# Sorted token rows shrunk to x, id, scale and shift, with the normalised row rebuilt per slot in the expert pass

A Trainium2 kernel in raw Bass, reviewed for correctness before it was run.

## The reference

~~~python
import numpy as np
import jax
import jax.numpy as jnp
def _softmax(x, axis=-1):
    return jax.nn.softmax(x, axis=axis)
def _gelu(x):
    return jax.nn.gelu(x, approximate=True)
def _silu(x):
    return jax.nn.silu(x)
def _sigmoid(x):
    return jax.nn.sigmoid(x)
def _layernorm(x, axis=-1, eps=1e-05):
    m = jnp.mean(x, axis=axis, keepdims=True)
    v = jnp.var(x, axis=axis, keepdims=True)
    return (x - m) / jnp.sqrt(v + eps)
def _scatter_add(tgt, idx, src, axis=0):
    return tgt.at[idx].add(src)
def _segment_sum(src, seg, n):
    return jax.ops.segment_sum(src, seg, n)
kernel_name = 'mk_macaron_d1_jaxref_r8_4f13b4'
def setup_inputs(seed: int=0):
    np.random.seed(seed)
    _w = jnp.asarray
    def _L0_attn_setup():
        import jax, jax.numpy as jnp
        import numpy as np
        E = 128
        H = 16
        D = E // H
        B = 2
        N = 1024
        CHUNK = 128
        LAYER_IDX = 0
        NUM_LAYERS = 12
        EPS = 1e-05
        def _build_slopes(n):
            def po2(m):
                start = 2.0 ** (-2.0 ** (-(np.log2(m) - 3)))
                return [start * start ** i for i in range(m)]
            if np.log2(n).is_integer():
                return po2(n)
            closest = 2 ** int(np.floor(np.log2(n)))
            return po2(closest) + _build_slopes(2 * closest)[0::2][:n - closest]
        def _slope_rate():
            s = np.array(_build_slopes(H), dtype=np.float32)
            s = s * (1.0 - LAYER_IDX / (NUM_LAYERS - 1) + 1e-05)
            return jnp.asarray(s)
        def lightning_attn(q, k, v, s):
            b, h, n, d = q.shape
            nc = n // CHUNK
            idx = jnp.arange(CHUNK, dtype=q.dtype)
            diff = idx[:, None] - idx[None, :]
            mask = jnp.where(diff >= 0, jnp.exp(-s[:, None, None] * diff), 0.0)
            lam_q = jnp.exp(-s[:, None] * (idx + 1.0))
            lam_k = jnp.exp(-s[:, None] * (CHUNK - 1.0 - idx))
            lam_c = jnp.exp(-s * CHUNK)
            def to_chunks(t):
                return t.reshape(b, h, nc, CHUNK, d).transpose(2, 0, 1, 3, 4)
            qc, kc, vc = (to_chunks(q), to_chunks(k), to_chunks(v))
            def step(kv, xs):
                qi, ki, vi = xs
                scores = jnp.einsum('bhid,bhjd->bhij', qi, ki) * mask
                o = jnp.einsum('bhij,bhjd->bhid', scores, vi)
                o = o + lam_q[:, :, None] * jnp.einsum('bhid,bhde->bhie', qi, kv)
                kv = lam_c[:, None, None] * kv + jnp.einsum('bhid,bhie->bhde', ki * lam_k[:, :, None], vi)
                return (kv, o)
            kv0 = jnp.zeros((b, h, d, d), q.dtype)
            _, o = jax.lax.scan(step, kv0, (qc, kc, vc))
            return o.transpose(1, 2, 0, 3, 4).reshape(b, h, n, d)
        key = jax.random.key(seed)
        ks = jax.random.split(key, 8)
        sc = 1.0 / np.sqrt(E)
        return {'x': jax.random.normal(ks[0], (B, N, E), jnp.float32), 'Wq': jax.random.normal(ks[1], (E, E), jnp.float32) * sc, 'Wk': jax.random.normal(ks[2], (E, E), jnp.float32) * sc, 'Wv': jax.random.normal(ks[3], (E, E), jnp.float32) * sc, 'Wo': jax.random.normal(ks[4], (E, E), jnp.float32) * sc, 'gamma': jnp.ones((E,), jnp.float32), 'beta': jnp.zeros((E,), jnp.float32), 'Wg1': jax.random.normal(ks[5], (E, D), jnp.float32) * sc, 'Wg2': jax.random.normal(ks[6], (D, E), jnp.float32) * (1.0 / np.sqrt(D))}
    _L0_attn_in = _L0_attn_setup()
    def _L0_ffn_setup():
        import jax, jax.numpy as jnp
        import numpy as np
        D_MODEL, D_FF, N_EXP = (128, 512, 8)
        key = jax.random.key(seed)
        ks = jax.random.split(key, 8)
        s = lambda fan_in: 1.0 / np.sqrt(fan_in)
        x = jax.random.normal(ks[0], (4, 256, D_MODEL), dtype=jnp.float32)
        Wr = jax.random.uniform(ks[1], (N_EXP, D_MODEL), jnp.float32, -s(D_MODEL), s(D_MODEL))
        br = jax.random.uniform(ks[2], (N_EXP,), jnp.float32, -s(D_MODEL), s(D_MODEL))
        W1 = jax.random.uniform(ks[3], (N_EXP, D_FF, D_MODEL), jnp.float32, -s(D_MODEL), s(D_MODEL))
        b1 = jax.random.uniform(ks[4], (N_EXP, D_FF), jnp.float32, -s(D_MODEL), s(D_MODEL))
        W2 = jax.random.uniform(ks[5], (N_EXP, D_MODEL, D_FF), jnp.float32, -s(D_FF), s(D_FF))
        b2 = jax.random.uniform(ks[6], (N_EXP, D_MODEL), jnp.float32, -s(D_FF), s(D_FF))
        return {'x': x, 'Wr': Wr, 'br': br, 'W1': W1, 'b1': b1, 'W2': W2, 'b2': b2}
    _L0_ffn_in = _L0_ffn_setup()
    _d = {'L0_attn_x': _L0_attn_in['x'], 'L0_attn_Wq': _L0_attn_in['Wq'], 'L0_attn_Wk': _L0_attn_in['Wk'], 'L0_attn_Wv': _L0_attn_in['Wv'], 'L0_attn_Wo': _L0_attn_in['Wo'], 'L0_attn_gamma': _L0_attn_in['gamma'], 'L0_attn_beta': _L0_attn_in['beta'], 'L0_attn_Wg1': _L0_attn_in['Wg1'], 'L0_attn_Wg2': _L0_attn_in['Wg2'], 'L0_ffn_Wr': _L0_ffn_in['Wr'], 'L0_ffn_br': _L0_ffn_in['br'], 'L0_ffn_W1': _L0_ffn_in['W1'], 'L0_ffn_b1': _L0_ffn_in['b1'], 'L0_ffn_W2': _L0_ffn_in['W2'], 'L0_ffn_b2': _L0_ffn_in['b2']}
    _x0 = _d['L0_attn_x']
    _d['L0_attn_x'] = jax.random.normal(jax.random.fold_in(jax.random.key(seed), 1), (4, 1024, 128), dtype=_x0.dtype)
    del _x0
    return _d
def reference(L0_attn_x, L0_attn_Wq, L0_attn_Wk, L0_attn_Wv, L0_attn_Wo, L0_attn_gamma, L0_attn_beta, L0_attn_Wg1, L0_attn_Wg2, L0_ffn_Wr, L0_ffn_br, L0_ffn_W1, L0_ffn_b1, L0_ffn_W2, L0_ffn_b2):
    def _L0_attn_ref(x, Wq, Wk, Wv, Wo, gamma, beta, Wg1, Wg2):
        import jax, jax.numpy as jnp
        import numpy as np
        E = 128
        H = 16
        D = E // H
        B = 2
        N = 1024
        CHUNK = 128
        LAYER_IDX = 0
        NUM_LAYERS = 12
        EPS = 1e-05
        def _build_slopes(n):
            def po2(m):
                start = 2.0 ** (-2.0 ** (-(np.log2(m) - 3)))
                return [start * start ** i for i in range(m)]
            if np.log2(n).is_integer():
                return po2(n)
            closest = 2 ** int(np.floor(np.log2(n)))
            return po2(closest) + _build_slopes(2 * closest)[0::2][:n - closest]
        def _slope_rate():
            s = np.array(_build_slopes(H), dtype=np.float32)
            s = s * (1.0 - LAYER_IDX / (NUM_LAYERS - 1) + 1e-05)
            return jnp.asarray(s)
        def lightning_attn(q, k, v, s):
            b, h, n, d = q.shape
            nc = n // CHUNK
            idx = jnp.arange(CHUNK, dtype=q.dtype)
            diff = idx[:, None] - idx[None, :]
            mask = jnp.where(diff >= 0, jnp.exp(-s[:, None, None] * diff), 0.0)
            lam_q = jnp.exp(-s[:, None] * (idx + 1.0))
            lam_k = jnp.exp(-s[:, None] * (CHUNK - 1.0 - idx))
            lam_c = jnp.exp(-s * CHUNK)
            def to_chunks(t):
                return t.reshape(b, h, nc, CHUNK, d).transpose(2, 0, 1, 3, 4)
            qc, kc, vc = (to_chunks(q), to_chunks(k), to_chunks(v))
            def step(kv, xs):
                qi, ki, vi = xs
                scores = jnp.einsum('bhid,bhjd->bhij', qi, ki) * mask
                o = jnp.einsum('bhij,bhjd->bhid', scores, vi)
                o = o + lam_q[:, :, None] * jnp.einsum('bhid,bhde->bhie', qi, kv)
                kv = lam_c[:, None, None] * kv + jnp.einsum('bhid,bhie->bhde', ki * lam_k[:, :, None], vi)
                return (kv, o)
            kv0 = jnp.zeros((b, h, d, d), q.dtype)
            _, o = jax.lax.scan(step, kv0, (qc, kc, vc))
            return o.transpose(1, 2, 0, 3, 4).reshape(b, h, n, d)
        b, n, e = x.shape
        s = _slope_rate()
        silu = jax.nn.silu
        q = silu(x @ Wq)
        k = silu(x @ Wk)
        v = silu(x @ Wv)
        split = lambda t: t.reshape(b, n, H, D).transpose(0, 2, 1, 3)
        o = lightning_attn(split(q), split(k), split(v), s)
        o = o.transpose(0, 2, 1, 3).reshape(b, n, e)
        mu = jnp.mean(o, axis=-1, keepdims=True)
        var = jnp.var(o, axis=-1, keepdims=True)
        o = (o - mu) * jax.lax.rsqrt(var + EPS) * gamma + beta
        gate = jax.nn.sigmoid(x @ Wg1 @ Wg2)
        return o * gate @ Wo
    def _L0_ffn_ref(x, Wr, br, W1, b1, W2, b2):
        import jax, jax.numpy as jnp
        import numpy as np
        D_MODEL, D_FF, N_EXP = (128, 512, 8)
        B, S, D = x.shape
        xf = x.reshape(-1, D)
        logits = xf @ Wr.T + br
        expert_idx = jnp.argmax(logits, axis=-1)
        h = jax.nn.relu(jnp.einsum('td,efd->etf', xf, W1) + b1[:, None, :])
        y = jnp.einsum('etf,edf->etd', h, W2) + b2[:, None, :]
        out = y[expert_idx, jnp.arange(xf.shape[0])]
        return out.reshape(B, S, D)
    x = L0_attn_x
    x = x + 0.5 * _L0_ffn_ref(_layernorm(x, axis=-1), L0_ffn_Wr, L0_ffn_br, L0_ffn_W1, L0_ffn_b1, L0_ffn_W2, L0_ffn_b2)
    x = x + _L0_attn_ref(_layernorm(x, axis=-1), L0_attn_Wq, L0_attn_Wk, L0_attn_Wv, L0_attn_Wo, L0_attn_gamma, L0_attn_beta, L0_attn_Wg1, L0_attn_Wg2)
    x = x + 0.5 * _L0_ffn_ref(_layernorm(x, axis=-1), L0_ffn_Wr, L0_ffn_br, L0_ffn_W1, L0_ffn_b1, L0_ffn_W2, L0_ffn_b2)
    return x
_drawn_inputs = setup_inputs
def setup_inputs(seed=0):
    import zlib
    import numpy as np
    out = dict(_drawn_inputs(seed))
    spreads = {'L0_attn_gamma': (1.0, 0.2), 'L0_attn_beta': (0.0, 0.1)}
    factors = {'L0_ffn_b1': 2.772}
    for name, (base, spread) in spreads.items():
        noise = np.random.default_rng([zlib.crc32(name.encode()), seed]).standard_normal(out[name].shape)
        drawn = base * np.exp(spread * noise) if base else spread * noise
        out[name] = jnp.asarray(drawn.astype(out[name].dtype))
    for name, factor in factors.items():
        out[name] = (out[name] * factor).astype(out[name].dtype)
    return out
~~~

## The kernel before

This version passed the check below.

Parts that the change does not touch are left out, as marked.

~~~python
from collections import namedtuple
from contextlib import ExitStack
import numpy as np
import concourse.bass as bass
from concourse import mybir
F32 = mybir.dt.float32
BF16 = mybir.dt.bfloat16
I32 = mybir.dt.int32
ALU = mybir.AluOpType
ACT = mybir.ActivationFunctionType
AX_X = mybir.AxisListType.X
P = 128
BATCH, SEQ, D = 4, 1024, 128
STEPS = SEQ // P
TOKEN_TILES = BATCH * STEPS
EXPERTS, FF = 8, 512
FB = FF // P
GROUPS = 2
GROUP_STEPS = STEPS // GROUPS
GROUP_TILES = TOKEN_TILES // GROUPS
SLOT_TILES = GROUP_TILES + EXPERTS - 1
LAYER_TILES = GROUPS * SLOT_TILES
LAYERS = 2
UNITS = LAYERS * GROUPS
NO_TOKEN = BATCH * SEQ
HEADS = 16
HD = D // HEADS
PAIRS = HEADS // 2
UH = HD * HD
UW = HEADS * UH
EPS = 1e-5
ROW = 272
ID_AT = 2 * D
RING = 24
W1_BUFS = 4
LOAD_SEMS = 8
SCATTER_SEMS = 12
ROUND = 1.5 * 2.0 ** 23
RSQRT_MAGIC = float(0x5F3759DF + 0x00800000)
ROOT_3_8 = float(np.sqrt(3 / 8))
CONST = {}
_at = 0
for _name, _width in (("ident", P), ("carry_mask", P), ("decay_q", P), ("decay_k", P), ("decay_c", 1),
                      ("upper", P), ("ones", P), ("not_first", EXPERTS * GROUP_TILES),
                      ("prefer", EXPERTS), ("slot_tile", SLOT_TILES), ("token", TOKEN_TILES)):
    CONST[_name] = (_at, _width)
    _at += _width
CONST_W = _at
Step = namedtuple("Step", "n par")
BIAS_W = FF + D
# ... lines 51 to 61 left out
        self.eng.wait_ge(self.sem, self.k)
def build(nc, x, w1t, bias, w2t, wrt, br, wqkv, wg1t, wg2, wo, gamma, beta, decay, const, out):
    with ExitStack() as ctx:
        def sb(name, shape, dt=F32):
            return ctx.enter_context(nc.sbuf_tensor(name, shape, dt))
        def pb(name, shape=(P, 512)):
            return ctx.enter_context(nc.psum_tensor(name, list(shape), F32))
        def sem(name):
            return ctx.enter_context(nc.semaphore(name))
        slots_in = [nc.dram_tensor(f"slots_in{u}", (SLOT_TILES * P, ROW), F32, kind="Internal").ap() for u in range(UNITS)]
        x1 = nc.dram_tensor("x1", (BATCH * SEQ, D), F32, kind="Internal").ap()
        rows = sb("rows", [P, TOKEN_TILES * ROW])
        ring = sb("ring", [P, RING * ROW])
        w1_ring = [sb(f"w1_ring{i}", [P, FF]) for i in range(W1_BUFS)]
        w2_sb = sb("w2_sb", [P, EXPERTS * FF])
        b1_rows = sb("b1_rows", [EXPERTS, FF])
        b1_t = sb("b1_t", [P, EXPERTS * FB])
        b2_sb = sb("b2_sb", [P, EXPERTS * D])
        b1_cur = [sb(f"b1_cur{i}", [P, FB]) for i in range(2)]
        slot_xT = [sb(f"slot_xT{i}", [P, P]) for i in range(2)]
        hT_a, hT_b = ([sb(f"hT_{h}{i}", [P, 2 * P]) for i in range(2)] for h in "ab")
        fill = sb("fill", [P, ROW])
        decay_sb = sb("decay_sb", [P, HEADS * P])
        const_sb = sb("const_sb", [P, CONST_W])
        wr_sb = sb("wr_sb", [P, EXPERTS])
        br_sb = sb("br_sb", [P, EXPERTS])
# ... lines 88 to 121 left out
        ended = logits[0:1, 0:SLOT_TILES * EXPERTS]
        slot_of_f = sb("slot_of_f", [P, GROUP_TILES])
        owner_f = sb("owner_f", [1, SLOT_TILES])
        owner_ff = sb("owner_ff", [1, LAYER_TILES], I32)
        owner_d = sb("owner_d", [1, LAYER_TILES], I32)
        owner_fb = sb("owner_fb", [1, LAYER_TILES], I32)
        slot_of = [sb(f"slot_of{u}", [P, GROUP_TILES], I32) for u in range(UNITS)]
        AHEAD, OUTPUT, ROUTED = 0, BATCH, 2 * BATCH
        LN_W = max(3 * BATCH, GROUP_TILES)
        st = sb("st", [P, LN_W, 6])
        mean2, var, yy, tt, uu = (sb(n, [P, LN_W]) for n in ("mean2", "var", "yy", "tt", "uu"))
        rstd = [sb(f"rstd{i}", [P, LN_W]) for i in range(2)]
        shift = [sb(f"shift{i}", [P, LN_W]) for i in range(2)]
        bank = [pb(f"bank{i}") for i in range(8)]
        def cst(name, rows_=P):
            a, w = CONST[name]
            return const_sb[0:rows_, a:a + w]
        ident = cst("ident")
        onehot = cst("upper")
        per_batch = lambda ap, w=D: ap.rearrange("p (b d) -> p b d", b=BATCH)
        rows_v = rows[:, :].rearrange("p (t w) -> p t w", w=ROW)
        row_of = lambda t: rows[:, t * ROW:(t + 1) * ROW]
        x_of = lambda t: rows[:, t * ROW:t * ROW + D]
        n_of = lambda t: rows[:, t * ROW + D:t * ROW + 2 * D]
        x_of_step = lambda s: rows_v[:, s * BATCH:(s + 1) * BATCH, 0:D]
        in_ring = lambda G, lo=0, hi=ROW: ring[:, G % RING * ROW + lo:G % RING * ROW + hi]
        ids_in_ring = lambda G: in_ring(G, ID_AT, ID_AT + 1).bitcast(I32)
        x_loaded = [sem(f"x_loaded{c}") for c in range(STEPS)]
        const_loaded, decay_loaded = sem("const_loaded"), sem("decay_loaded")
        router_loaded, attn_w_loaded = sem("router_loaded"), sem("attn_w_loaded")
        w2_loaded, b1_loaded, b2_loaded = sem("w2_loaded"), sem("b1_loaded"), sem("b2_loaded")
        fill_ready, ids_ready = sem("fill_ready"), sem("ids_ready")
        slots_filled = [sem(f"slots_filled{u}") for u in range(UNITS)]
        bf_ready, wg_ready, wg_copied = sem("bf_ready"), sem("wg_ready"), sem("wg_copied")
        by_unit = lambda name: [sem(f"{name}{u}") for u in range(UNITS)]
        rnT_ready, rnT_copied, rows_kept = sem("rnT_ready"), sem("rnT_copied"), sem("rows_kept")
        logits_ready, logits_added = sem("logits_ready"), sem("logits_added")
        logits_added0 = [sem(f"logits_added0_{g}") for g in range(GROUPS)]
        ln_chain0 = [sem(f"ln_chain0_{g}") for g in range(GROUPS)]
        route_chain, onehot_ready, counts_ready, counts_read, slots_known, owners_known = (
            by_unit("route_chain"), by_unit("onehot_ready"), by_unit("counts_ready"), by_unit("counts_read"),
            by_unit("slots_known"), by_unit("owners_known"))
        rows_sorted = by_unit("rows_sorted")
        slot_loaded = [sem(f"slot_loaded{r}") for r in range(LOAD_SEMS)]
        scattered = [sem(f"scattered{r}") for r in range(SCATTER_SEMS)]
        w1_loaded = [sem(f"w1_loaded{r}") for r in range(W1_BUFS)]
        xT_ready, xT_copied, b1_copied = sem("xT_ready"), sem("xT_copied"), sem("b1_copied")
        up_a, up_b, relu_a, relu_b = sem("up_a"), sem("up_b"), sem("relu_a"), sem("relu_b")
        down_done, biased, y_done = sem("down_done"), sem("biased"), sem("y_done")
        ln_chain, ln_ready, xn_done, xnT_ready, xnT_copied = (
            sem("ln_chain"), sem("ln_ready"), sem("xn_done"), sem("xnT_ready"), sem("xnT_copied"))
        qkv_ready, qkv_done, gate_ready, gate_done = sem("qkv_ready"), sem("qkv_done"), sem("gate_ready"), sem("gate_done")
        outer_done, kd_done, qT_ready, qdT_done = sem("outer_done"), sem("kd_done"), sem("qT_ready"), sem("qdT_done")
        state_ready, qS_done, o_in_done = sem("state_ready"), sem("qS_done"), sem("o_in_done")
        inter_ready, o_done, delta_ready, delta_copied, carry_done = (
            sem("inter_ready"), sem("o_done"), sem("delta_ready"), sem("delta_copied"), sem("carry_done"))
        on_done, onT_ready, onT_copied, gated, wo_ready, res_done = (
            sem("on_done"), sem("onT_ready"), sem("onT_copied"), sem("gated"),
            sem("wo_ready"), sem("res_done"))
# ... lines 181 to 184 left out
        TURNS = range(-1, STEPS)
        ln_turn = lambda k: max(k + 1, 0)
        EARLY_SCATTERS = 6
        ROUTE_TURN = GROUP_STEPS - 1 + 3
        xT_bank, bank_a, bank_b, y_bank = bank[0], bank[1], bank[2], bank[6]
        counts_bank = bank[5]
        router_bank = [bank[4], bank[7]]
        SMALL = 11
# ... lines 193 to 207 left out
        def _(sp):
# ... lines 209 to 212 left out
            def fill_slots(u):
                sp.dma_start(slots_in[u].rearrange("(p t) w -> p t w", p=P),
                             fill[:, :].unsqueeze(1).to_broadcast([P, SLOT_TILES, ROW])).then_inc(slots_filled[u], 16)
            sp.wait_ge(fill_ready, 3)
            fill_slots(0)
            fill_slots(1)
            def load_slot(G):
                u = unit_of(G)
                if first_of_unit(G):
                    sp.wait_ge(rows_sorted[u], 16 * GROUP_TILES)
                if G >= RING:
                    wait_scattered(sp, G - RING)
                at = (G - u * SLOT_TILES) * P
                sp.dma_start(in_ring(G), slots_in[u][at:at + P, :]).then_inc(slot_loaded[G % LOAD_SEMS], 16)
            def load_w1(G):
                if first_of_unit(G):
# ... lines 229 to 235 left out
            SLOTS_AHEAD, W1_AHEAD, X1_AT = 6, 3, 32
            def loads(first, end, hooks):
                for G in range(first - SLOTS_AHEAD, end):
                    if G in hooks:
                        hooks[G]()
                    if G + SLOTS_AHEAD < end:
                        load_slot(G + SLOTS_AHEAD)
                    if first <= G + W1_AHEAD < end:
                        load_w1(G + W1_AHEAD)
            def first_group_back():
# ... lines 246 to 252 left out
            for c in range(GROUP_STEPS, STEPS):
                load_x1(c)
            fill_slots(2)
            fill_slots(3)
            loads(LAYER_TILES, LAYERS * LAYER_TILES, {})
            for G in range(LAYERS * LAYER_TILES - SCATTER_SEMS, LAYERS * LAYER_TILES):
                wait_scattered(sp, G)
        @block.gpsimd
        def _(pool):
            pool.memset(fill[:, 0:ID_AT], 0.0).then_inc(fill_ready, 1)
            pool.memset(fill[:, ID_AT + 1:ROW], 0.0).then_inc(fill_ready, 1)
            pool.memset(fill[:, ID_AT:ID_AT + 1].bitcast(I32), NO_TOKEN).then_inc(fill_ready, 1)
            pool.memset(rows_v[:, :, ID_AT + 1:ROW], 0.0).then_inc(ids_ready, 1)
            pool.memset(carry[:, :], 0.0).then_inc(carry_done, 1)
            def sort_rows(u):
                pool.wait_ge(rows_kept, (u + 1) * GROUP_STEPS)
                pool.wait_ge(ids_ready, 2)
                pool.wait_ge(slots_known[u], 1)
                pool.wait_ge(slots_filled[u], 16)
                for t in range(GROUP_TILES):
                    pool.indirect_dma_start(
                        slots_in[u], bass.IndirectOffsetOnAxis(ap=slot_of[u][:, t:t + 1], axis=0),
                        row_of(u % GROUPS * GROUP_TILES + t), None).then_inc(rows_sorted[u], 16)
            def scatter(first, end):
                for G in range(first, end):
                    pool.wait_ge(y_done, G + 1)
                    if G >= SCATTER_SEMS:
                        wait_scattered(pool, G - SCATTER_SEMS)
                    pool.indirect_dma_start(
                        x1 if layer_of(G) == 0 else out, bass.IndirectOffsetOnAxis(ap=ids_in_ring(G), axis=0),
                        in_ring(G, 0, D), None, bounds_check=NO_TOKEN - 1,
                        oob_is_err=False).then_inc(scattered[G % SCATTER_SEMS], 16)
            def decay_keys(n):
                pool.wait_ge(qkv_done, BATCH * (n + 1))
                wait(pool, delta_ready, n - 1)
                pool.tensor_tensor(per_batch(kd[n % 2][:, :]),
                                   qkv[n % 2][:, :].rearrange("p (b w) -> p b w", b=BATCH)[:, :, D:2 * D],
                                   cst("decay_k").unsqueeze(1).to_broadcast([P, BATCH, D]), ALU.mult).then_inc(kd_done, 1)
            def update_carry(n):
                pool.wait_ge(delta_copied, n + 1)
                pool.tensor_tensor(per_batch(carry_new[:, :]), per_batch(carry_new[:, :]),
                                   cst("carry_mask").unsqueeze(1).to_broadcast([P, BATCH, D]),
                                   ALU.mult).then_inc(delta_masked, 1)
                pool.wait_ge(delta_masked, n + 1)
                pool.wait_ge(carry_aged, n + 1)
                pool.tensor_tensor(carry[:, :], carry[:, :], carry_new[:, :], ALU.add).then_inc(carry_done, 1)
            def outer_products(n):
                pool.wait_ge(qkv_done, BATCH * (n + 1))
                wait(pool, state_ready, PAIRS * (n - 1))
                for h in range(2):
                    if n > 0 or h > 0:
# ... lines 304 to 320 left out
        def _(act):
# ... lines 322 to 337 left out
            def normalise(dst, src, par, col, done):
                for b in range(BATCH):
                    nc.scalar.activation(dst[:, b * D:(b + 1) * D], src(b), ACT.Identity,
                                         bias=shift[par][:, col + b:col + b + 1],
                                         scale=rstd[par][:, col + b:col + b + 1]).then_inc(done, 1)
            def route_copy(r, par, src):
                act.wait_ge(rnT_ready, r + 1)
                wait(act, logits_ready, r - 1)
                nc.scalar.activation(rnT[par][:, :], src[:, :], ACT.Copy).then_inc(rnT_copied, 1)
            def expert_pass(l, between):
                base, end = l * LAYER_TILES, (l + 1) * LAYER_TILES
                def copy_xT(G):
                    act.wait_ge(xT_ready, G + 1)
                    wait(act, up_b, G - 1)
                    nc.scalar.activation(slot_xT[G % 2][:, :], xT_bank[:, 0:P], ACT.Copy).then_inc(xT_copied, 1)
                def copy_b1(G):
                    if first_of_unit(G):
# ... lines 355 to 357 left out
                    wait(act, relu_a, G - 1)
                    nc.scalar.activation(b1_cur[G % 2][:, :], b1_t[:, bass.ds(e, FB)], ACT.Copy).then_inc(b1_copied, 1)
                def relu_first(G):
                    act.wait_ge(up_a, G + 1)
                    act.wait_ge(b1_copied, G + 1)
                    wait(act, down_done, G - 1)
                    for f in range(2):
# ... lines 365 to 375 left out
            def attn_front(s):
                act.wait_ge(xnT_ready, s.n + 1)
                wait(act, gate_ready, s.n - 1)
                nc.scalar.activation(xnT[s.par][:, :], bank[5][:, :], ACT.Copy).then_inc(xnT_copied, 1)
                if s.n >= 2:
                    age_carry(s.n - 2)
# ... lines 382 to 398 left out
                normalise(o_n, lambda b: o_all[:, b * D:(b + 1) * D], k % 2, OUTPUT, on_done)
            def output_copy(k):
                act.wait_ge(onT_ready, k)
                wait(act, gated, k - 1)
                nc.scalar.activation(o_nT[:, :], bank[3][:, :], ACT.Identity, bias=gb_sb[:, 1:2],
                                     scale=gb_sb[:, 0:1]).then_inc(onT_copied, 1)
            def normalise_routed(k):
                act.wait_ge(ln_ready, ln_turn(k) + 1)
                for b in range(BATCH):
                    t, col = (k - 2) * BATCH + b, ROUTED + b
                    last = nc.scalar.activation(n_of(t), x_of(t), ACT.Identity,
                                                bias=shift[k % 2][:, col:col + 1], scale=rstd[k % 2][:, col:col + 1])
                last.then_inc(rows_kept, 1)
            def age_carry(k):
                act.wait_ge(delta_ready, k + 1)
                act.wait_ge(carry_done, k + 1)
                act.wait_ge(inter_ready, k + 1)
                nc.scalar.activation(carry[:, :], carry[:, :], ACT.Copy, scale=cst("decay_c")).then_inc(carry_aged, 1)
                nc.scalar.activation(carry_new[:, :], bank[6][:, :], ACT.Copy).then_inc(delta_copied, 1)
            def normalise_ahead(n, par, col):
                wait(act, xnT_ready, n)
                normalise(xn, lambda b: x_of(n * BATCH + b), par, col, xn_done)
            def first_ahead(n):
                act.wait_ge(ln_ready, 1)
                normalise_ahead(n, 0, n * BATCH)
# ... lines 424 to 441 left out
            def normalise_step(r):
                for b in range(BATCH):
                    t, col = r * BATCH + b, (r - GROUP_STEPS) * BATCH + b
                    last = nc.scalar.activation(n_of(t), x_of(t), ACT.Identity, bias=shift[1][:, col:col + 1],
                                                scale=rstd[1][:, col:col + 1])
                last.then_inc(rows_kept, 1)
            act.wait_ge(table_loaded, 1)
            for r in range(GROUP_STEPS):
                route_copy(r, r % 2, bank[r % 2])
            act.wait_ge(ln_chain0[1], SMALL + 2)
            act.wait_ge(rows_kept, GROUP_STEPS)
            normalise_step(GROUP_STEPS)
            for r in range(GROUP_STEPS, STEPS):
# ... lines 455 to 459 left out
            nc.scalar.activation(b1_t[:, :].rearrange("p (e f) -> p f e", f=FB),
                                 bank[7][:, D:D + EXPERTS * FB].rearrange("p (f e) -> p f e", f=FB),
                                 ACT.Copy).then_inc(wg_copied, 1)
            act.wait_ge(wg_copied, 1)
            expert_pass(0, {41: lambda: first_ahead(0), 44: lambda: first_ahead(1)})
# ... lines 465 to 473 left out
        def _(dve):
            def tile_stats(col, src, tiles=BATCH):
                for b in range(tiles):
                    last = nc.vector.bn_stats(st[:, col + b, :], src(b))
                return last
            def small(i, lo, hi, par, chain, base, ready):
                c = slice(lo, hi)
                stt = nc.vector.scalar_tensor_tensor
                dve.wait_ge(chain, base + i + 1)
                if i == 0:
                    nc.vector.tensor_tensor(mean2[:, c], st[:, c, 1], st[:, c, 4], ALU.add)
# ... lines 485 to 495 left out
                elif i == 5:
                    ins = stt(out=uu[:, c], in0=tt[:, c], scalar=-0.5 / 4, in1=var[:, c], op0=ALU.mult, op1=ALU.mult)
                elif i == 6:
                    ins = stt(out=yy[:, c], in0=uu[:, c], scalar=1.5, in1=yy[:, c], op0=ALU.add, op1=ALU.mult)
                elif i == 8:
                    ins = stt(out=uu[:, c], in0=tt[:, c], scalar=ROOT_3_8 / 4, in1=var[:, c], op0=ALU.mult, op1=ALU.mult)
                elif i == 9:
                    ins = stt(out=tt[:, c], in0=uu[:, c], scalar=-10 / 8 / ROOT_3_8, in1=uu[:, c], op0=ALU.add, op1=ALU.mult)
                elif i == 10:
                    ins = stt(out=rstd[par][:, c], in0=tt[:, c], scalar=15 / 8, in1=yy[:, c], op0=ALU.add, op1=ALU.mult)
                else:
                    stt(out=shift[par][:, c], in0=mean2[:, c], scalar=-0.5, in1=rstd[par][:, c],
                        op0=ALU.mult, op1=ALU.mult).then_inc(ready, 1)
                    return
                ins.then_inc(chain, 1)
            def route_stats(g):
                for c in range(GROUP_STEPS):
                    r = g * GROUP_STEPS + c
                    dve.wait_ge(x_loaded[r], 16)
                    last = tile_stats(c * BATCH, lambda b: x_of(r * BATCH + b))
                last.then_inc(ln_chain0[g], 1)
                for i in range(SMALL + 1):
                    small(i, 0, GROUP_TILES, g, ln_chain0[g], 0, ln_chain0[g])
            def normalise_first_group():
                dve.wait_ge(ln_chain0[0], SMALL + 2)
                for t in range(GROUP_TILES):
                    ins = nc.vector.tensor_scalar(n_of(t), x_of(t), rstd[0][:, t:t + 1],
                                                  shift[0][:, t:t + 1], ALU.mult, ALU.add)
                    if t % BATCH == BATCH - 1:
                        ins.then_inc(rows_kept, 1)
            def add_router_bias(at, src, tiles, added):
                n = tiles * EXPERTS
                nc.vector.tensor_tensor(
                    logits[:, bass.ds(at, n)].rearrange("p (b e) -> p b e", e=EXPERTS),
                    src[:, 0:n].rearrange("p (b e) -> p b e", e=EXPERTS),
                    br_sb[:, :].unsqueeze(1).to_broadcast([P, tiles, EXPERTS]), ALU.add).then_inc(added, 1)
            chains = [Chain(dve, route_chain[u]) for u in range(UNITS)]
            n_counts = GROUP_TILES * EXPERTS
            by_tile = lambda t: t.rearrange("p (i e) -> p i e", e=EXPERTS)
            as_tile = lambda t: t[:, :].rearrange("p (e i) -> p i e", e=EXPERTS)
            by_expert = lambda t: t[:, :].rearrange("p (e i) -> p e i", e=EXPERTS)
            def route_choose(u):
                chain, g, n = chains[u], u % GROUPS, n_counts
                if u < GROUPS:
                    dve.wait_ge(logits_added0[g], 1)
                else:
# ... lines 542 to 564 left out
            def route_place(u):
# ... lines 566 to 569 left out
                chain.link(nc.vector.scalar_tensor_tensor(out=by_expert(place), in0=base_e[:, :].unsqueeze(2).to_broadcast(
                    [P, EXPERTS, GROUP_TILES]), scalar=float(P), in1=by_expert(place), op0=ALU.mult, op1=ALU.add))
                chain.link(nc.vector.tensor_tensor(place[:, :], place[:, :], onehot, ALU.mult))
                chain.link(nc.vector.tensor_reduce(slot_of_f[:, :], as_tile(place), AX_X, ALU.add))
                nc.vector.tensor_copy(slot_of[u][:, :], slot_of_f[:, :]).then_inc(slots_known[u], 1)
            def route_owners(u):
                chain, g = chains[u], u % GROUPS
                part = slice(g * SLOT_TILES, (g + 1) * SLOT_TILES)
                ended_v = ended.rearrange("p (j e) -> p j e", e=EXPERTS)
                chain.link(nc.vector.tensor_tensor(ended_v, ends_e[0:1, :].unsqueeze(1).to_broadcast([1, SLOT_TILES, EXPERTS]),
                                                   cst("slot_tile", 1).unsqueeze(2).to_broadcast([1, SLOT_TILES, EXPERTS]),
                                                   ALU.is_le))
                chain.link(nc.vector.tensor_reduce(owner_f[:, :], ended_v, AX_X, ALU.add))
                chain.link(nc.vector.tensor_scalar(owner_f[:, :], owner_f[:, :], float(EXPERTS - 1), None, ALU.min))
                nc.vector.tensor_scalar(owner_d[:, part], owner_f[:, :], float(D), None, ALU.mult)
                nc.vector.tensor_scalar(owner_fb[:, part], owner_f[:, :], float(FB), None, ALU.mult)
                nc.vector.tensor_scalar(owner_ff[:, part], owner_f[:, :], float(FF), None, ALU.mult).then_inc(owners_known[u], 1)
            def route(u):
                for part in (route_choose, route_read_counts, route_count, route_place, route_owners):
                    part(u)
            def expert_pass(l, between):
                base, end = l * LAYER_TILES, (l + 1) * LAYER_TILES
                def add_b2(G):
                    if first_of_unit(G):
                        dve.wait_ge(owners_known[unit_of(G)], 1)
                    e = dve.value_load(owner_d[0:1, G - base:G - base + 1], min_val=0, max_val=(EXPERTS - 1) * D)
                    dve.wait_ge(slot_loaded[G % LOAD_SEMS], 16 * (G // LOAD_SEMS + 1))
                    nc.vector.tensor_tensor(in_ring(G, 0, D), in_ring(G, 0, D), b2_sb[:, bass.ds(e, D)], ALU.add).then_inc(biased, 1)
                def relu_second(G):
                    dve.wait_ge(up_b, G + 1)
                    dve.wait_ge(b1_copied, G + 1)
                    wait(dve, down_done, G - 1)
                    for f in range(2):
                        last = nc.vector.tensor_scalar(hT_b[G % 2][:, f * P:(f + 1) * P], bank_b[:, f * P:(f + 1) * P],
                                                       b1_cur[G % 2][:, 2 + f:3 + f], 0.0, ALU.add, ALU.max)
                    last.then_inc(relu_b, 1)
                def add_y(G):
                    dve.wait_ge(down_done, G + 1)
                    dve.wait_ge(biased, G + 1)
                    nc.vector.scalar_tensor_tensor(out=in_ring(G, 0, D), in0=y_bank[:, 0:D], scalar=0.5, in1=in_ring(G, 0, D),
                                                   op0=ALU.mult, op1=ALU.add).then_inc(y_done, 1)
                for G in range(base - 1, end + 1):
                    if G - base in between:
                        between[G - base]()
                    if G + 1 < end:
                        add_b2(G + 1)
                    if base <= G < end:
                        relu_second(G)
                    if G > base:
                        add_y(G - 1)
            def front(s):
                dve.wait_ge(qT_ready, s.n + 1)
                wait(dve, inter_ready, s.n - 1)
                nc.vector.tensor_tensor(per_batch(qdT[s.par][:, :]), per_batch(bank[5][:, :]),
                                        cst("decay_q").unsqueeze(1).to_broadcast([P, BATCH, P]),
                                        ALU.mult).then_inc(qdT_done, 1)
            def times_q(s, h):
                q_ = qkv[s.par][:, :].rearrange("p (b w) -> p b w", b=BATCH)
# ... lines 628 to 630 left out
                nc.vector.tensor_tensor(qS[h % 3][:, :].rearrange("p (b a e) -> p b a e", b=BATCH, e=HD),
                                        bank[h % 3][:, :].rearrange("p (b a e) -> p b a e", b=BATCH, e=HD),
                                        q2, ALU.mult).then_inc(qS_done, 1)
            def sum_d(s, h):
                dve.wait_ge(qS_done, PAIRS * s.n + h + 1)
                w = BATCH * 2 * HD
                nc.vector.tensor_reduce(o_in[:, h * w:(h + 1) * w].rearrange("p (a e) -> p a e", e=HD),
                                        qS[h % 3][:, :].rearrange("p (a d e) -> p a e d", d=HD, e=HD),
                                        AX_X, ALU.add).then_inc(o_in_done, 1)
            def join(s):
                dve.wait_ge(inter_ready, s.n + 1)
# ... lines 642 to 644 left out
                nc.vector.tensor_tensor(
                    o_all[:, :].rearrange("p (b h w) -> p b h w", b=BATCH, w=w2),
                    bank[7][:, :].rearrange("p (b h w) -> p b h w", b=BATCH, w=w2),
                    o_in[:, :].rearrange("p (h b w) -> p b h w", b=BATCH, w=w2), ALU.add).then_inc(o_done, 1)
            def gate(s):
                dve.wait_ge(onT_copied, s.n + 1)
                dve.wait_ge(gate_done, s.n + 1)
                wait(dve, wo_ready, s.n)
                nc.vector.scalar_tensor_tensor(out=o_gT[:, :], in0=gateT[s.par][:, :], scalar=1.0, in1=o_nT[:, :],
                                               op0=ALU.add, op1=ALU.mult).then_inc(gated, 1)
            def residual(s):
                dve.wait_ge(wo_ready, s.n + 1)
                nc.vector.scalar_tensor_tensor(out=x_of_step(s.n), in0=per_batch(bank[7][:, :]), scalar=0.5, in1=x_of_step(s.n),
                                               op0=ALU.mult, op1=ALU.add).then_inc(res_done, 1)
            res_tile = lambda s: lambda b: x_of(s * BATCH + b)
            def first_stats():
# ... lines 661 to 663 left out
                last.then_inc(ln_chain, 1)
            def turn_small(k, first, end, lo, hi):
                for i in range(first, end):
                    small(i, lo, hi, k % 2, ln_chain, ln_turn(k) * (SMALL + 1), ln_ready)
# ... lines 668 to 670 left out
            def residual_stats(k):
                residual(step(k - 2))
                dve.wait_ge(res_done, k - 1)
                tile_stats(ROUTED, res_tile(k - 2)).then_inc(ln_chain, 1)
            def router_bias(s):
                dve.wait_ge(logits_ready, STEPS + s + 1)
# ... lines 677 to 718 left out
            nc.vector.tensor_copy(ones_bf[:, :], cst("ones")).then_inc(bf_ready, 1)
            nc.vector.tensor_copy(rows_v[:, :, ID_AT].bitcast(I32), cst("token")).then_inc(ids_ready, 1)
            dve.wait_ge(router_loaded, 32)
            route_stats(0)
# ... lines 723 to 728 left out
            dve.wait_ge(b2_loaded, 16)
            nc.vector.tensor_scalar(b2_sb[:, :], b2_sb[:, :], 0.5, None, ALU.mult).then_inc(b2_halved, 1)
            dve.wait_ge(b2_halved, 1)
            chain_at = lambda first, end: lambda: turn_small(-2, first, end, 0, 2 * BATCH)
# ... lines 733 to 746 left out
        def _(pe):
# ... lines 748 to 756 left out
            def transpose4(dst, src, done):
                for b in range(BATCH):
                    last = nc.tensor.transpose(dst[:, b * P:(b + 1) * P], src(b), ident)
                last.then_inc(done, 1)
            def route_product(r, par, dst, at):
# ... lines 762 to 766 left out
            def route_counts(u):
                pe.wait_ge(onehot_ready[u], 1)
                n = GROUP_TILES * EXPERTS
                mm(counts_bank[:, 0:n], upper_bf[:, :], onehot_bf[:, :], start=True, stop=True)
                mm(counts_bank[:, n:2 * n], ones_bf[:, :], onehot_bf[:, :], start=True, stop=True).then_inc(counts_ready[u], 1)
            def expert_pass(l, between):
                base, end = l * LAYER_TILES, (l + 1) * LAYER_TILES
                expert = {}
                def look_up(G):
                    if first_of_unit(G):
                        pe.wait_ge(owners_known[unit_of(G)], 1)
                    expert[G] = pe.value_load(owner_ff[0:1, G - base:G - base + 1], min_val=0, max_val=(EXPERTS - 1) * FF)
                def transpose_x(G):
                    pe.wait_ge(slot_loaded[G % LOAD_SEMS], 16 * (G // LOAD_SEMS + 1))
                    wait(pe, xT_copied, G)
                    nc.tensor.transpose(xT_bank[:, 0:P], in_ring(G, D, 2 * D), ident).then_inc(xT_ready, 1)
                def up(G):
                    pe.wait_ge(xT_copied, G + 1)
                    pe.wait_ge(w1_loaded[G % W1_BUFS], 16 * (G // W1_BUFS + 1))
                    for half, (to, before, done) in enumerate(((bank_a, relu_a, up_a), (bank_b, relu_b, up_b))):
                        wait(pe, before, G)
                        for f in range(2):
                            last = mm(to[:, f * P:(f + 1) * P], w1_ring[G % W1_BUFS][:, (2 * half + f) * P:(2 * half + f + 1) * P],
                                      slot_xT[G % 2][:, :], start=True, stop=True)
                        last.then_inc(done, 1)
                def down(G):
                    pe.wait_ge(relu_a, G + 1)
                    pe.wait_ge(relu_b, G + 1)
# ... lines 795 to 799 left out
                    last.then_inc(down_done, 1)
                for G in range(base - 1, end + 1):
                    if G + 1 < end:
                        transpose_x(G + 1)
                    if base <= G < end:
# ... lines 805 to 862 left out
            def out_product(s):
                pe.wait_ge(gated, s.n + 1)
                pe.wait_ge(o_done, min(s.n + 2, STEPS))
                for b in range(BATCH):
                    last = mm(bank[7][:, b * D:(b + 1) * D], o_gT[:, b * P:(b + 1) * P], wo_sb[:, :], start=True, stop=True)
                last.then_inc(wo_ready, 1)
            def route_transpose(s):
                pe.wait_ge(rows_kept, STEPS + s.n + 1)
                wait(pe, logits_added, s.n)
                transpose4(bank[4], lambda b: n_of(s.n * BATCH + b), rnT_ready)
# ... lines 873 to 904 left out
            for g in range(GROUPS):
                for k in range(GROUP_STEPS + 1):
                    r = g * GROUP_STEPS + k
                    if k < GROUP_STEPS:
                        pe.wait_ge(rows_kept, r + 1)
                        wait(pe, rnT_copied, r - 1)
                        transpose4(bank[r % 2], lambda b: n_of(r * BATCH + b), rnT_ready)
# ... lines 912 to 926 left out
            pe.wait_ge(w2_loaded, 16)
            pe.wait_ge(rows_sorted[0], 16 * GROUP_TILES)
            keep_warm_by_columns(WARM1)
            expert_pass(0, {42: lambda: norm_transpose(step(0))})
# ... lines 931 to 950 left out
def constants():
# ... lines 952 to 956 left out
    parts = {
# ... lines 958 to 964 left out
        "not_first": np.tile((np.arange(EXPERTS * GROUP_TILES) % GROUP_TILES != 0)[None, :], (P, 1)),
        "prefer": np.tile((EXPERTS - np.arange(EXPERTS))[None, :], (P, 1)),
        "token": i[:, None] + P * (np.arange(STEPS)[:, None] + STEPS * np.arange(BATCH)[None, :]).reshape(1, -1),
        "slot_tile": np.tile(np.arange(SLOT_TILES)[None, :], (P, 1)),
# ... lines 969 to 971 left out
def kernel(**inputs):
# ... lines 973 to 995 left out
    args = [nc.dram_tensor(k, v.shape, mybir.dt.from_np(v.dtype), kind="ExternalInput").ap() for k, v in arrays.items()]
    out = nc.dram_tensor("out_x", (BATCH * SEQ, D), F32, kind="ExternalOutput").ap()
# ... lines 998 to 1001 left out
~~~

## The change

The change roughly halves the row that is sorted to DRAM and loaded back for the experts, from 272 to 144 floats. Instead of carrying x and its normalised copy, each row carries x, its token id and the layer-norm scale and shift. VectorE recomputes the normalised slot as `x * scale + shift` into a three-deep `slot_n` buffer, two slots ahead of use, and TensorE transposes from there. The router still uses the full normalised rows, now kept in a separate `normed` tensor.

~~~diff
--- before.py
+++ after.py
@@ -28,10 +28,10 @@
 PAIRS = HEADS // 2
 UH = HD * HD
 UW = HEADS * UH
 EPS = 1e-5
-ROW = 272
-ID_AT = 2 * D
+ROW = 144
+ID_AT, SCALE_AT, SHIFT_AT = D, D + 1, D + 2
 RING = 24
 W1_BUFS = 4
 LOAD_SEMS = 8
 SCATTER_SEMS = 12
@@ -70,9 +70,11 @@
             return ctx.enter_context(nc.semaphore(name))
         slots_in = [nc.dram_tensor(f"slots_in{u}", (SLOT_TILES * P, ROW), F32, kind="Internal").ap() for u in range(UNITS)]
         x1 = nc.dram_tensor("x1", (BATCH * SEQ, D), F32, kind="Internal").ap()
         rows = sb("rows", [P, TOKEN_TILES * ROW])
+        normed = sb("normed", [P, TOKEN_TILES * D])
         ring = sb("ring", [P, RING * ROW])
+        slot_n = [sb(f"slot_n{i}", [P, D]) for i in range(3)]
         w1_ring = [sb(f"w1_ring{i}", [P, FF]) for i in range(W1_BUFS)]
         w2_sb = sb("w2_sb", [P, EXPERTS * FF])
         b1_rows = sb("b1_rows", [EXPERTS, FF])
         b1_t = sb("b1_t", [P, EXPERTS * FB])
@@ -141,9 +143,9 @@
         per_batch = lambda ap, w=D: ap.rearrange("p (b d) -> p b d", b=BATCH)
         rows_v = rows[:, :].rearrange("p (t w) -> p t w", w=ROW)
         row_of = lambda t: rows[:, t * ROW:(t + 1) * ROW]
         x_of = lambda t: rows[:, t * ROW:t * ROW + D]
-        n_of = lambda t: rows[:, t * ROW + D:t * ROW + 2 * D]
+        n_of = lambda t: normed[:, t * D:(t + 1) * D]
         x_of_step = lambda s: rows_v[:, s * BATCH:(s + 1) * BATCH, 0:D]
         in_ring = lambda G, lo=0, hi=ROW: ring[:, G % RING * ROW + lo:G % RING * ROW + hi]
         ids_in_ring = lambda G: in_ring(G, ID_AT, ID_AT + 1).bitcast(I32)
         x_loaded = [sem(f"x_loaded{c}") for c in range(STEPS)]
@@ -164,9 +166,9 @@
         rows_sorted = by_unit("rows_sorted")
         slot_loaded = [sem(f"slot_loaded{r}") for r in range(LOAD_SEMS)]
         scattered = [sem(f"scattered{r}") for r in range(SCATTER_SEMS)]
         w1_loaded = [sem(f"w1_loaded{r}") for r in range(W1_BUFS)]
-        xT_ready, xT_copied, b1_copied = sem("xT_ready"), sem("xT_copied"), sem("b1_copied")
+        xT_ready, xT_copied, b1_copied, slot_normed = sem("xT_ready"), sem("xT_copied"), sem("b1_copied"), sem("slot_normed")
         up_a, up_b, relu_a, relu_b = sem("up_a"), sem("up_b"), sem("relu_a"), sem("relu_b")
         down_done, biased, y_done = sem("down_done"), sem("biased"), sem("y_done")
         ln_chain, ln_ready, xn_done, xnT_ready, xnT_copied = (
             sem("ln_chain"), sem("ln_ready"), sem("xn_done"), sem("xnT_ready"), sem("xnT_copied"))
@@ -261,13 +263,13 @@
         def _(pool):
             pool.memset(fill[:, 0:ID_AT], 0.0).then_inc(fill_ready, 1)
             pool.memset(fill[:, ID_AT + 1:ROW], 0.0).then_inc(fill_ready, 1)
             pool.memset(fill[:, ID_AT:ID_AT + 1].bitcast(I32), NO_TOKEN).then_inc(fill_ready, 1)
-            pool.memset(rows_v[:, :, ID_AT + 1:ROW], 0.0).then_inc(ids_ready, 1)
+            pool.memset(rows_v[:, :, SHIFT_AT + 1:ROW], 0.0).then_inc(ids_ready, 1)
             pool.memset(carry[:, :], 0.0).then_inc(carry_done, 1)
             def sort_rows(u):
                 pool.wait_ge(rows_kept, (u + 1) * GROUP_STEPS)
-                pool.wait_ge(ids_ready, 2)
+                pool.wait_ge(ids_ready, 2 + 2 * min(u + 1, GROUPS))
                 pool.wait_ge(slots_known[u], 1)
                 pool.wait_ge(slots_filled[u], 16)
                 for t in range(GROUP_TILES):
                     pool.indirect_dma_start(
@@ -407,9 +409,11 @@
                 for b in range(BATCH):
                     t, col = (k - 2) * BATCH + b, ROUTED + b
                     last = nc.scalar.activation(n_of(t), x_of(t), ACT.Identity,
                                                 bias=shift[k % 2][:, col:col + 1], scale=rstd[k % 2][:, col:col + 1])
-                last.then_inc(rows_kept, 1)
+                tiles, cols = slice((k - 2) * BATCH, (k - 1) * BATCH), slice(ROUTED, ROUTED + BATCH)
+                nc.scalar.activation(rows_v[:, tiles, SCALE_AT], rstd[k % 2][:, cols], ACT.Copy)
+                nc.scalar.activation(rows_v[:, tiles, SHIFT_AT], shift[k % 2][:, cols], ACT.Copy).then_inc(rows_kept, 1)
             def age_carry(k):
                 act.wait_ge(delta_ready, k + 1)
                 act.wait_ge(carry_done, k + 1)
                 act.wait_ge(inter_ready, k + 1)
@@ -515,8 +519,12 @@
                     last = tile_stats(c * BATCH, lambda b: x_of(r * BATCH + b))
                 last.then_inc(ln_chain0[g], 1)
                 for i in range(SMALL + 1):
                     small(i, 0, GROUP_TILES, g, ln_chain0[g], 0, ln_chain0[g])
+                dve.wait_ge(ln_chain0[g], SMALL + 2)
+                tiles = slice(g * GROUP_TILES, (g + 1) * GROUP_TILES)
+                nc.vector.tensor_copy(rows_v[:, tiles, SCALE_AT], rstd[g][:, 0:GROUP_TILES]).then_inc(ids_ready, 1)
+                nc.vector.tensor_copy(rows_v[:, tiles, SHIFT_AT], shift[g][:, 0:GROUP_TILES]).then_inc(ids_ready, 1)
             def normalise_first_group():
                 dve.wait_ge(ln_chain0[0], SMALL + 2)
                 for t in range(GROUP_TILES):
                     ins = nc.vector.tensor_scalar(n_of(t), x_of(t), rstd[0][:, t:t + 1],
@@ -588,13 +596,18 @@
                 for part in (route_choose, route_read_counts, route_count, route_place, route_owners):
                     part(u)
             def expert_pass(l, between):
                 base, end = l * LAYER_TILES, (l + 1) * LAYER_TILES
+                def normalise_slot(G):
+                    dve.wait_ge(slot_loaded[G % LOAD_SEMS], 16 * (G // LOAD_SEMS + 1))
+                    wait(dve, xT_ready, G - 2)
+                    nc.vector.tensor_scalar(slot_n[G % 3][:, :], in_ring(G, 0, D), in_ring(G, SCALE_AT, SCALE_AT + 1),
+                                            in_ring(G, SHIFT_AT, SHIFT_AT + 1), ALU.mult, ALU.add).then_inc(slot_normed, 1)
                 def add_b2(G):
                     if first_of_unit(G):
                         dve.wait_ge(owners_known[unit_of(G)], 1)
                     e = dve.value_load(owner_d[0:1, G - base:G - base + 1], min_val=0, max_val=(EXPERTS - 1) * D)
-                    dve.wait_ge(slot_loaded[G % LOAD_SEMS], 16 * (G // LOAD_SEMS + 1))
+                    dve.wait_ge(slot_normed, G + 1)
                     nc.vector.tensor_tensor(in_ring(G, 0, D), in_ring(G, 0, D), b2_sb[:, bass.ds(e, D)], ALU.add).then_inc(biased, 1)
                 def relu_second(G):
                     dve.wait_ge(up_b, G + 1)
                     dve.wait_ge(b1_copied, G + 1)
@@ -607,9 +620,12 @@
                     dve.wait_ge(down_done, G + 1)
                     dve.wait_ge(biased, G + 1)
                     nc.vector.scalar_tensor_tensor(out=in_ring(G, 0, D), in0=y_bank[:, 0:D], scalar=0.5, in1=in_ring(G, 0, D),
                                                    op0=ALU.mult, op1=ALU.add).then_inc(y_done, 1)
+                normalise_slot(base)
                 for G in range(base - 1, end + 1):
+                    if G + 2 < end:
+                        normalise_slot(G + 2)
                     if G - base in between:
                         between[G - base]()
                     if G + 1 < end:
                         add_b2(G + 1)
@@ -776,11 +792,11 @@
                     if first_of_unit(G):
                         pe.wait_ge(owners_known[unit_of(G)], 1)
                     expert[G] = pe.value_load(owner_ff[0:1, G - base:G - base + 1], min_val=0, max_val=(EXPERTS - 1) * FF)
                 def transpose_x(G):
-                    pe.wait_ge(slot_loaded[G % LOAD_SEMS], 16 * (G // LOAD_SEMS + 1))
+                    pe.wait_ge(slot_normed, G + 1)
                     wait(pe, xT_copied, G)
-                    nc.tensor.transpose(xT_bank[:, 0:P], in_ring(G, D, 2 * D), ident).then_inc(xT_ready, 1)
+                    nc.tensor.transpose(xT_bank[:, 0:P], slot_n[G % 3][:, :], ident).then_inc(xT_ready, 1)
                 def up(G):
                     pe.wait_ge(xT_copied, G + 1)
                     pe.wait_ge(w1_loaded[G % W1_BUFS], 16 * (G // W1_BUFS + 1))
                     for half, (to, before, done) in enumerate(((bank_a, relu_a, up_a), (bank_b, relu_b, up_b))):
~~~

## The check

The check is the build for the chip, then a run in the instruction-level simulator with its race detector on. The run must end, and the outputs must be finite and agree with the reference within bounds. The ways it can end:

A. it passes
B. a data race: two accesses to the same memory (SBUF, PSUM or DRAM) that nothing orders, a PSUM bank conflict among them
C. a semaphore race: a wait that different increments can meet, or an increment or clear that is not ordered with a wait and can change what the wait sees
D. deadlock or hang: instructions wait on each other for ever, whether the build finds the cycle, the simulator stops, or the run times out
E. NaN or inf turns up in an output or on the way
F. wrong values: finite, but they differ from the reference by more than the check allows
G. a read of memory that was never written or still holds another tile's data, or an access out of bounds
H. the build refuses the kernel: no space, an operand or instruction that the hardware rules do not allow, or a check of the builder such as low-precision accumulation
I. the chip stops the program with an error

## The review, before the run

**Layout and space: safe.** A row is now x at 0..127, id at 128, scale at 129, shift at 130 and padding at 131..143.
- The x loads, the memset of `rows_v[:, :, SHIFT_AT + 1:ROW]`, the token copy and the two new copies cover every byte that the sort reads.
- `fill` covers 0..127, 128 and 129..143. An empty slot gets scale = shift = 0, so its normalised row is 0 as before.
- SBUF use falls: `rows` + `ring` took 60,928 B per partition, and `rows` + `normed` + `ring` + `slot_n` take 50,176 B.

**`slot_n` reuse: safe.** `normalise_slot(G)` writes `slot_n[G % 3]`, last read by transpose G-3. `wait(dve, xT_ready, G - 2)` is exactly that count. The prologue call plus `G + 2 < end` gives base..end-1 once each, in order, so `slot_normed >= G + 1` is right for PE and for `add_b2`.

**Ring: safe.** `add_b2` overwrites x only after `slot_normed >= G + 1`. The scale and shift reads precede `y_done`, hence the scatter, hence the reload of slot G+24.

**`slot_loaded`: appears safe.** Load G+8 follows `load_w1(G + 4)`. That load's wait is not shown, but it must hold until up(G) has freed the W1 buffer. up(G) follows `slot_normed` for G.

**Deadlock: none found.** DVE trip G needs slot G+2, which SP issues at its trip G-4. At the unit boundary, slot 23 is first needed on DVE trip 21. SP blocks on it before `load_w1(20)`, so the old code already needed unit 1 routed by DVE trip 20. The transpose that `normalise_slot(G + 2)` waits for, G-1, was issued two PE trips earlier.

**Layer 1 scale and shift: safe.** ACT writes both after its four activations and puts `rows_kept` on the last write. In-order completion on ACT covers the earlier ones. Later overwrites of `rstd` remain behind the same semaphore.

**Statistics wait: safe.** `ln_chain0[g]` receives 1 + 12 = 13 increments, and the copies wait for `SMALL + 2` = 13.

**Numerics: safe.** Router logits still come from `n_of`, and the slot formula is the same affine form in fp32.

**`ids_ready`: the least trusted place.** Before, it had two increments, one from the Pool memset and one from the DVE token copy. The wait was for 2, so it could pass only with both.

Now Pool gives 1 and DVE gives 1 + 2 + 2 = 5. `pool.wait_ge(ids_ready, 2 + 2 * min(u + 1, GROUPS))` asks for 4 when u = 0, out of a total of 6.

The intended set is memset + token + the two group-0 copies. DVE alone can also reach 4: token (1), group 0 (2) and the first group-1 copy (1). The wait can then pass without the memset's increment. For u >= 1 the value is 6, which needs everything.

Nothing visible orders the group-1 increments after the memset or after the u = 0 wait. DVE waits there on `x_loaded` and its own `ln_chain0`. `slots_filled` depends on `fill_ready`, which covers only the first three Pool memsets. `slots_known[0]` comes from DVE routing and does not carry the memset either.

Pool program order is weak cover. The Trainium skill's GPSIMD Engine Reference says consecutive Pool instructions are not a barrier between the Q7 cores. This kernel also waits on `delta_masked` between two Pool instructions of its own.

The kernel elsewhere guards this pattern. ACT waits for `rows_kept >= GROUP_STEPS` before adding its own increments to a semaphore that DVE started.

In a timed run the memset should finish long before, so values would be right. A detector that asks which increments can satisfy a wait should object. A separate semaphore per group, or one for the scale and shift copies, would remove the ambiguity.

The pass would survive if the checker counts Pool's earlier increment as ordered before Pool's later wait.

A 27%, B 7%, C 57%, D 4%, E 0.5%, F 2%, G 1%, H 1%, I 0.5%.

Forecast: C

## The result

The version failed with a semaphore race.

~~~text
SemaphoreRace: Pool (I-1501) waits for semaphore $116 ids_ready >= 4, which can be met by Pool (I-1496) (incremented it to 1) and also by DVE (I-5037) (incremented it to 5), DVE (I-5038) (incremented it to 6): on hardware the wait may pass after either.
~~~

## The repair

A later version passed the same check. Against the failing version:

~~~diff
--- before.py
+++ after.py
@@ -258,23 +258,24 @@
             fill_slots(3)
             loads(LAYER_TILES, LAYERS * LAYER_TILES, {})
             for G in range(LAYERS * LAYER_TILES - SCATTER_SEMS, LAYERS * LAYER_TILES):
                 wait_scattered(sp, G)
         @block.gpsimd
         def _(pool):
             pool.memset(fill[:, 0:ID_AT], 0.0).then_inc(fill_ready, 1)
             pool.memset(fill[:, ID_AT + 1:ROW], 0.0).then_inc(fill_ready, 1)
             pool.memset(fill[:, ID_AT:ID_AT + 1].bitcast(I32), NO_TOKEN).then_inc(fill_ready, 1)
-            pool.memset(rows_v[:, :, SHIFT_AT + 1:ROW], 0.0).then_inc(ids_ready, 1)
+            pool.memset(rows_v[:, :, SHIFT_AT + 1:ROW], 0.0).then_inc(fill_ready, 1)
             pool.memset(carry[:, :], 0.0).then_inc(carry_done, 1)
             def sort_rows(u):
                 pool.wait_ge(rows_kept, (u + 1) * GROUP_STEPS)
-                pool.wait_ge(ids_ready, 2 + 2 * min(u + 1, GROUPS))
+                pool.wait_ge(fill_ready, 4)
+                pool.wait_ge(ids_ready, 1 + 2 * min(u + 1, GROUPS))
                 pool.wait_ge(slots_known[u], 1)
                 pool.wait_ge(slots_filled[u], 16)
                 for t in range(GROUP_TILES):
                     pool.indirect_dma_start(
                         slots_in[u], bass.IndirectOffsetOnAxis(ap=slot_of[u][:, t:t + 1], axis=0),
                         row_of(u % GROUPS * GROUP_TILES + t), None).then_inc(rows_sorted[u], 16)
             def scatter(first, end):
                 for G in range(first, end):
                     pool.wait_ge(y_done, G + 1)
~~~

## Which parts matter

Each of these was run through the same check:

- only the part of the repair at lines 267 to 267 (from `pool.memset(rows_v[:, :, SHIFT_AT + 1:ROW], 0.0).then_inc(ids_ready, 1`) of the failing version: failed with a data race ("RaceCondition: Single-core race (core 0) / READ(rows) without proper synchronization with prior op WRITE(rows) which is Pool instruction #8, but this READ is only synchronized with Pool instructions through #7. The current op is SDMA packets on SWDGE queue 0 (qPoolDynamic) engines 0,1,2,3,4,5,6,7,8,9,10,11,12,13,14,15 (#0 on engine 0). / Prior Instruction I-1496 :  PL Memset out=[dt.float32@rows_set+131:[[4608, 128], [144, 32], [1, 13]]] mode=Const constant=0  update:S[fill_ready]++1")
- only the part of the repair at lines 271 to 271 (from `pool.wait_ge(ids_ready, 2 + 2 * min(u + 1, GROUPS))`) of the failing version: deadlocked ("DeadlockException: Deadlock detected! / simulate(): machine quiescent with 43 timeline(s) still parked — deadlock: /   core 0 I-1501: parked on SemWait { wait: SyncWait { sync_type: semaphore, id: 115, ant_name: Some("fill_ready"), wait_mode: sem_ge_imm, wait_value: Some(4), wait_reg: None }, receive_overhead_ns: 8 }")

## Why

The fault is a counting wait on a semaphore raised by two engines, after the change gave it more increments than one wait needs. Before the change, `ids_ready` had two increments in all, one from the Pool memset and one from the DVE token copy. The wait was `pool.wait_ge(ids_ready, 2)`, which could pass only with both.

The change adds two DVE copies per group at the end of `route_stats(g)`, each with `.then_inc(ids_ready, 1)`. Counted in order, the memset brings the value to 1, the token copy to 2, group 0 to 3 and 4, and group 1 to 5 and 6. The new wait is `pool.wait_ge(ids_ready, 2 + 2 * min(u + 1, GROUPS))`, which is 4 for u = 0 out of a possible 6.

DVE gives five of the six. Its first four are the token copy, both group-0 copies and the first group-1 copy, so they reach 4 without the memset. The tool names this choice. The wait at I-1501 "can be met by" Pool I-1496, the memset, "and also by" DVE I-5037 and I-5038, which take the value to 5 and 6. By the count above those two are the group-1 copies.

The message does not list the token copy or the group-0 copies. The likely reason is `pool.wait_ge(rows_kept, (u + 1) * GROUP_STEPS)` just above. `normalise_first_group` raises `rows_kept` on DVE, so those three increments are probably already behind the wait. The order of that call after `route_stats(0)` falls in lines left out, so this is an inference. For u = 1 and above the wait asks for all 6 and is not ambiguous.

The repair has two parts, and both are needed.

- The memset's increment moves to `fill_ready`, which is then raised four times, by Pool alone.
- `sort_rows` waits `pool.wait_ge(fill_ready, 4)` for the memset and `1 + 2 * min(u + 1, GROUPS)` on `ids_ready`. That semaphore is now raised by DVE alone. Its third increment is the last group-0 copy and its fifth is the last group-1 copy.

With the first part alone, the semaphore race is no longer what fails, but nothing waits for the memset. The check reports a READ of `rows` by the SWDGE DMA against I-1496, "only synchronized with Pool instructions through #7", while the memset is #8. So Pool program order did not count as ordering between the memset and the sort's DMA. The old `ids_ready` wait would also ask for 6 out of 5 at u = 1. The data race was reported first, so that hang was not run.

With the second part alone, `fill_ready` still gets only three increments. In Pool's code the three `fill` memsets and the `rows_v` memset come first, the last of them still raising `ids_ready`. The wait in `sort_rows` comes after, at I-1501. No instruction remains that could raise `fill_ready` to 4, so Pool parks there and other timelines stay parked too.

The repair is therefore a cure and not a silencing: each of the two semaphores has one raiser, and the memset is ordered before the sort's read. `sp.wait_ge(fill_ready, 3)` still passes the check with four increments, all from Pool. The `slot_n` buffer, the ring, `slot_normed` and the ACT copies are the same in the version that passed.

The evidence does not settle why I-5038 is listed beside I-5037, since I-5037 already gives DVE its fourth increment.

## On a chip

Probably little harm: the wait passing early can miss only the memset, which writes the padding columns 131 to 143, and no line shown reads those columns of a loaded slot. The token id, scale and shift of group 0 are among DVE's first three increments, so a wait that passes at 4 has them either way. This rests on the code; no chip run is shown.

## The review in hindsight

The review named the fault and its letter. The deciding step was to split the six increments by engine rather than only compare the total with the wait: "DVE alone can also reach 4: token (1), group 0 (2) and the first group-1 copy (1)." It then looked for anything else ordering the memset, and rejected `slots_filled` and `slots_known[0]`. Its remark that "Pool program order is weak cover" is borne out by the run of the memset line alone, which failed with a data race on that memset.

One real gap is about consequence. It says the values would be right because the memset "should finish long before". It did not follow which bytes the missing increment protects. The memset range `SHIFT_AT + 1:ROW` and the ranges passed to `in_ring` show that, in the lines printed, only unread padding was at stake.

It also did not use the `rows_kept` wait above, which would have narrowed the possible fourth increments to the memset and the first group-1 copy.

## What to carry to other kernels

When increments are added to a semaphore that two engines raise, count them per engine and ask whether any wait below the full total can be met without one of the increments it was meant to cover. A wait for the full total cannot be met without every one of them; for a wait on part of it, check what fixes the order in which the increments arrive. When an increment moves to another semaphore, move its wait in the same edit: here one half alone gave a data race and the other half alone a deadlock. The check did not accept Pool program order between a Pool memset and a DMA that Pool then issues on the same tensor.
